# A change to a kernel

A Trainium2 kernel in raw Bass. Each change is traced through the code before it is run; then its result is given, and at the end why.

## The inputs

From the reference program:

~~~python
kernel_name = 'mk_xattn_ffn_d2_seqx_r8_beb0a2'
~~~

The reference program's inputs, by name, type and shape:

~~~text
x: float32 [16, 128, 256]
ctx_512: float32 [16, 128, 64]
L0_ffn_classifier_w: float32 [12, 256]
L0_ffn_e_score_correction_bias: float32 [12]
L0_ffn_gate_w: float32 [8, 128, 256]
L0_ffn_up_w: float32 [8, 128, 256]
L0_ffn_down_w: float32 [8, 256, 128]
L1_xattn_Wq: float32 [2048, 256]
L1_xattn_w_kc_q: float32 [16, 128, 192]
L1_xattn_w_kc_kv: float32 [16, 128, 64]
L1_xattn_W_qr: float32 [16, 192, 64]
L1_xattn_W_kr: float32 [16, 64, 64]
L1_xattn_Wo: float32 [256, 2048]
L1_ffn_w_gate: float32 [1024, 256]
L1_ffn_w_up: float32 [1024, 256]
L1_ffn_w_down: float32 [256, 1024]
~~~

## The kernel

This version passes the check below. Parts that the changes do not touch are left out, as marked.

~~~python
from contextlib import ExitStack
import concourse.bass as bass
import numpy as np
from concourse import mybir
F32 = mybir.dt.float32
F32R = mybir.dt.float32r
BF16 = mybir.dt.bfloat16
U32 = mybir.dt.uint32
ALU = mybir.AluOpType
ACT = mybir.ActivationFunctionType
AX = mybir.AxisListType
B, S, E = 16, 128, 256
CE = 64
# ... lines 14 to 17 left out
KV, G, D = 8, 4, 8
KV4 = KV // 2
PARTS = 3
QROWS = PARTS * KV4 * D
AROWS = QROWS + KV
VCOLS = KV * (D + 1)
# ... lines 24 to 32 left out
def wait(engine, semaphore, value):
    if isinstance(value, int) and value <= 0:
        return
    engine.wait_ge(semaphore, value)
def inside(n, count):
    return not isinstance(n, int) or 0 <= n < count
def spread(ap, axis, count):
    v = ap.unsqueeze(axis)
    shape = list(v.shape)
    shape[axis] = count
    return v.to_broadcast(shape)
def run_of(ap, j, count=4):
    return ap.rearrange("p (j b) s -> p j b s", b=count)[:, j, :, :]
def load_stage(nc, m, d):
    with ExitStack() as scope:
        sem = lambda name: scope.enter_context(nc.semaphore(name))
# ... lines 49 to 51 left out
        parts_made, stats_made, var_made, half_made = sem("parts_made"), sem("stats_made"), sem("var_made"), sem("half_made")
# ... lines 53 to 62 left out
        def _(act):
            act.dma_start(m.ktraw[:, :, :, :], d["ctx_rows"]).then_inc(ctxt_loaded, 16)
            act.dma_start(m.ident[:, :], d["ident"]).then_inc(const_loaded, 16)
            act.dma_start(m.diag[:, :], d["diag"]).then_inc(const_loaded, 16)
            act.dma_start(m.route_bias[:, :], d["route_bias"]).then_inc(const_loaded, 16)
            act.dma_start(m.route_number[:, :], d["route_number"]).then_inc(const_loaded, 16)
            act.dma_start(m.c[:, :, :], d["ctx"]).then_inc(ctx_loaded, 16)
            act.wait_ge(ctxt_loaded, 16)
            for i in range(4):
                act.activation(m.kt[:, 4 * i:4 * i + 4, :, :], m.ktraw[:, 4 * i:4 * i + 4, :, :],
                               ACT.Copy).then_inc(kt_hi, 1)
            act.wait_ge(const_loaded, 64)
            act.activation(m.ident16[:, :], m.ident[:, :], ACT.Copy)
            act.wait_ge(ctx_loaded, 16)
        @block.vector
        def _(dve):
            for i in range(4):
                dve.wait_ge(x_loaded[i], 16)
                for b in range(4 * i, 4 * i + 4):
                    dve.bn_stats(m.parts[:, b, :], m.x[:, b, :]).then_inc(parts_made, 1)
            mean_and_variance(dve, m, parts_made, stats_made)
            for i in range(4):
                dve.wait_ge(kt_hi, i + 1)
                rows = slice(KV4 * D, 2 * KV4 * D)
                dve.tensor_tensor(m.kt[rows, 4 * i:4 * i + 4, :, :], m.ktraw[rows, 4 * i:4 * i + 4, :, :],
                                  m.kt[rows, 4 * i:4 * i + 4, :, :].bitcast(F32), ALU.subtract).then_inc(kt_lo, 1)
        @block.gpsimd
        def _(pool):
            pool.memset(m.minus_half[:, :], -0.5).then_inc(half_made, 1)
            pool.memset(m.eps[:, :], EPS)
# ... lines 93 to 100 stand in the diff
    pool.tensor_scalar(m.var[:, :], m.mv[:, :, 1], EPS, None, ALU.add).then_inc(var_made, 1)
    pool.wait_ge(var_made, 1)
    pool.tensor_tensor(m.rstd[:, :, 0], m.var[:, :], m.minus_half[:, :], ALU.pow).then_inc(var_made, 1)
def grouped_attention(nc, m):
    scale = float(D) ** -0.5
    with ExitStack() as scope:
        sb = lambda name, shape, dt=F32: scope.enter_context(nc.sbuf_tensor(name, shape, dt))
        sem = lambda name: scope.enter_context(nc.semaphore(name))
        y = sb("y", [S, E])
        ysplit = [sb(f"ysplit{i}", [S, 2 * G, PARTS, KV4 * D]) for i in range(2)]
        qt = [sb(f"qt{i}", [AROWS, 2, G, S], F32R) for i in range(2)]
        bd = [sb(f"bd{i}", [AROWS, 2, KV4, S], F32R) for i in range(2)]
        va = [sb(f"va{i}", [S, KV, VCOLS]) for i in range(2)]
        negmax = [sb(f"negmax{i}", [S, G, KV]) for i in range(2)]
        pt = [sb(f"pt{i}", [S, G * S]) for i in range(2)]
        osb = sb("osb", [VCOLS, G * S])
        rec = sb("rec", [S, G, KV])
        att = sb("att", [S, G, KV, D])
# ... lines 119 to 135 stand in the diff
            with engine.Fori(1, B // 2 - 1) as i:
                body(2 * i, 0)
# ... lines 138 to 187 stand in the diff
                    pe.wait_ge(va_made, n + 1)
                    wait(pe, out_kept, n)
                pe.matmul(out_t[0:VCOLS, :], va[par][:, k, :], pt[k % 2][:, :],
# ... lines 191 to 197 stand in the diff
                        t = pe.transpose(q_t[half][0:QROWS, g * S:(g + 1) * S],
                                         ysplit[par][:, 2 * g + half, :, :].rearrange("s p c -> s (p c)"),
                                         m.ident[:, :])
                    t.then_inc(q_turned, 1)
            steps(pe, body)
        @block.scalar
# ... lines 204 to 209 stand in the diff
                        wait(act, weighted, 8 * (n - 1) + k - 1)
                        act.activation(pt[k % 2][:, :], scores_t[k % 2], ACT.Exp, scale=scale).then_inc(exp_made, 1)
                    if k == 0 and inside(n + 1, B):
                        act.wait_ge(y_made, n + 2)
                        wait(act, q_turned, 2 * n)
# ... lines 215 to 234 stand in the diff
                    dve.tensor_scalar(y[:, :], m.x[:, n + 1, :], m.mv[:, n + 1, 0:1], m.rstd[:, n + 1, :],
                                      ALU.subtract, ALU.mult).then_inc(y_made, 1)
                for k in range(KV):
                    if inside(n, B):
                        dve.wait_ge(scored, 8 * n + k + 1)
                        half, g = k // G, k % G
                        if k == 0:
                            wait(dve, max_turned, n - 1)
# ... lines 243 to 278 stand in the diff
                pool.memset(va[i][:, :, :], 0.0).then_inc(va_zero, 1)
            pool.wait_ge(va_zero, 2)
            for i in range(2):
                flat = va[i][:, :, :].rearrange("s k c -> s (k c)")
# ... lines 283 to 292 stand in the diff
                    c = k * (VCOLS + D + 1)
                    t = pool.tensor_copy(flat[:, c:c + D], m.c[:, n, k * D:(k + 1) * D])
                    if k == KV - 1:
                        t.then_inc(va_made, 1)
                split_weights(n)
            def split_weights(n):
                raw = m.wraw[:, :].rearrange("p (n c) -> p n c", n=B)
                split = m.wsplit[:, :, :].rearrange("p a (n c) -> p a n c", n=B)
                pool.tensor_copy(split[:, 0, n, :], raw[:, n, :]).then_inc(w_hi, 1)
                pool.wait_ge(w_hi, n + 1)
                pool.tensor_tensor(split[:, 1, n, :], raw[:, n, :], split[:, 0, n, :].bitcast(F32),
                                   ALU.subtract)
            pool.wait_ge(m.experts_loaded, 64)
            pool.tensor_copy(m.routes[:, 0, :, :], m.routes_raw[:, :, :]).then_inc(routes_hi, 1)
            pool.wait_ge(routes_hi, 1)
            pool.tensor_tensor(m.routes[:, 1, :, :], m.routes_raw[:, :, :], m.routes[:, 0, :, :].bitcast(F32),
                               ALU.subtract)
            body(0, 0)
            body(1, 1)
            with pool.Fori(1, B // 2) as i:
                body(2 * i, 0)
                body(2 * i + 1, 1)
            pool.wait_ge(stats_made, B)
            reciprocal_deviation(pool, m, var_made)
def turn_rows(nc, m, routes=False):
    with ExitStack() as scope:
        sb = lambda name, shape, dt=F32: scope.enter_context(nc.sbuf_tensor(name, shape, dt))
        sem = lambda name: scope.enter_context(nc.semaphore(name))
# ... lines 321 to 324 left out
        pair = lambda part, n: m.yt[:, part, :, :, :].rearrange("p k (n b) s -> p n k b s", b=2)[:, n, :, :, :]
# ... lines 326 to 328 left out
        def steps(engine, body):
            body(0)
            with engine.Fori(1, GROUPS) as j:
                body(j)
            body(GROUPS)
        @block.tensor
        def _(pe):
            def body(j):
                if inside(j, GROUPS):
                    for par in range(2):
                        n = 2 * j + par
                        pe.wait_ge(y_made, 2 * (n + 1))
                        wait(pe, y_lo, n - 1)
                        for k in range(HALVES):
                            for b in range(2):
                                t = pe.transpose(y_ps[par][:, k, b, :], y[par][:, b, k * 128:(k + 1) * 128], m.ident[:, :])
                        t.then_inc(y_turned, 1)
                if routes and inside(j - 1, GROUPS):
                    pe.wait_ge(y_lo, 2 * j)
                    wait(pe, logits_kept, j - 1)
                    for k in range(HALVES):
                        for q, (py, pw) in enumerate(PRODUCTS):
                            t = pe.matmul(logit_ps[0:ROUTES, :], m.routes[:, pw, k, :],
                                          run_of(m.yt[:, py, k, :, :], j - 1).rearrange("p b s -> p (b s)"),
                                          start=(k == 0 and q == 0), stop=(k == HALVES - 1 and q == 2))
                    t.then_inc(logits_made, 1)
            steps(pe, body)
        @block.scalar
        def _(act):
            def body(j):
                if inside(j, GROUPS):
                    for par in range(2):
                        n = 2 * j + par
                        act.wait_ge(y_turned, n + 1)
                        act.activation(pair(0, n), y_ps[par], ACT.Copy).then_inc(y_hi, 1)
                if routes and inside(j - 1, GROUPS):
                    act.wait_ge(logits_made, j)
                    act.activation(m.logits_t[:, j - 1, :], logit_ps[0:ROUTES, :], ACT.Copy).then_inc(logits_kept, 1)
            steps(act, body)
        @block.vector
        def _(dve):
            def normalise(n, par):
                wait(dve, y_turned, n - 1)
                for b in range(2):
                    dve.tensor_scalar(y[par][:, b, :], m.x[:, 2 * n + b, :], m.mv[:, 2 * n + b, 0:1],
                                      m.rstd[:, 2 * n + b, :], ALU.subtract, ALU.mult).then_inc(y_made, 1)
# ... lines 375 to 377 left out
            def body(j):
                if inside(j, GROUPS):
                    normalise(2 * j, 0)
                if inside(j - 1, GROUPS):
                    split(2 * j - 1, 1)
                if inside(j, GROUPS):
                    normalise(2 * j + 1, 1)
                    split(2 * j, 0)
            steps(dve, body)
# ... lines 387 to 391 left out
def choose_routes(dve, m, r, then):
    big = 1e30
    over = lambda v: spread(v, 2, ROUTES)
    then(dve.tensor_reduce(r.total[:, :], r.e[:, :, :], AX.X, ALU.add))
    then(dve.reciprocal(r.total[:, :], r.total[:, :]))
    then(dve.tensor_tensor(r.e[:, :, :], r.e[:, :, :], over(r.total[:, :]), ALU.mult))
    then(dve.tensor_tensor(r.biased[:, :, :], r.e[:, :, :], spread(m.route_bias[:, :], 1, B), ALU.add))
    for k, mask in enumerate((r.first, r.second)):
        then(dve.tensor_reduce(r.best[:, :], r.biased[:, :, :], AX.X, ALU.max))
        then(dve.tensor_tensor(mask[:, :, :], r.biased[:, :, :], over(r.best[:, :]), ALU.is_equal))
        then(dve.scalar_tensor_tensor(out=r.number[:, :, :], in0=mask[:, :, :], scalar=-2.0 * ROUTES,
                                      in1=spread(m.route_number[:, :], 1, B), op0=ALU.mult, op1=ALU.add))
        then(dve.tensor_reduce(r.best[:, :], r.number[:, :, :], AX.X, ALU.min))
        then(dve.tensor_tensor(mask[:, :, :], r.number[:, :, :], over(r.best[:, :]), ALU.is_equal))
        if k == 0:
            then(dve.scalar_tensor_tensor(out=r.biased[:, :, :], in0=mask[:, :, :], scalar=-big,
                                          in1=r.biased[:, :, :], op0=ALU.mult, op1=ALU.add))
    then(dve.tensor_tensor(r.first[:, :, :], r.first[:, :, :], r.second[:, :, :], ALU.add))
    then(dve.scalar_tensor_tensor(out=r.e[:, :, :], in0=r.e[:, :, :], scalar=TOP_SCALE, in1=r.first[:, :, :],
                                  op0=ALU.mult, op1=ALU.mult))
def routed_experts(nc, m, d):
    with ExitStack() as scope:
        sb = lambda name, shape, dt=F32: scope.enter_context(nc.sbuf_tensor(name, shape, dt))
        sem = lambda name: scope.enter_context(nc.semaphore(name))
# ... lines 416 to 433 left out
        gate_ps, up_ps = [m.bank(0), m.bank(2)], [m.bank(1), m.bank(3)]
        down_ps = m.ps[:, 4:6, :].rearrange("s c (b e) -> s (c b) e", b=2)
        weight_ps, mx_ps = m.bank(6), m.ps16[:, 1, 0:CHUNK]
        logit_ps = m.bank(7)[:, 0:B * ROUTES].rearrange("s (b r) -> s b r", b=B)
        w_at = lambda part, c, width: m.wsplit[:, part, c:c + width]
        logits_turned, route, centred, exp_made = sem("logits_turned"), sem("route"), sem("centred"), sem("route_exp")
# ... lines 440 to 444 left out
        x_made, parts_made, stats_made, var_made = (sem(n) for n in ("e_x", "e_parts", "e_stats", "e_var"))
# ... lines 446 to 450 left out
        def steps(engine, step, routes=lambda: None):
            def group(j):
                for x in range(EXPERTS):
                    step(EXPERTS * j + x, j, x)
                    if isinstance(j, int) and x == 0:
                        routes()
            group(0)
            with engine.Fori(1, GROUPS) as j:
                group(j)
            for x in range(3):
                step(UNITS + x, GROUPS, x)
# ... lines 462 to 478 left out
        def _(pe):
            def routes():
                pe.wait_ge(route, ROUTE_STEPS)
                for g in range(GROUPS):
                    wait(pe, w_lo, g)
                    for s in range(4):
                        t = pe.transpose(weight_ps[0:WROWS, s * S:(s + 1) * S], weights[:, 4 * g + s, :],
                                         m.ident[:, :])
# ... lines 487 to 489 left out
            def step(u, j, x):
                par, old = x % 2, 1 - x % 2
# ... lines 492 to 506 left out
                if inside(u - 2, UNITS):
                    expert = (x - 2) % EXPERTS
                    pe.wait_ge(h_lo, u - 1)
                    if expert == 0:
                        wait(pe, x_made, j)
# ... lines 512 to 526 left out
            for b in range(B):
                t = pe.transpose(logit_ps[:, b, :], m.logits_t[:, b // 4, (b % 4) * S:(b % 4 + 1) * S],
                                 m.ident[0:ROUTES, 0:ROUTES])
            t.then_inc(logits_turned, 1)
            steps(pe, step, routes)
        @block.scalar
        def _(act):
            def routes():
                for g in range(GROUPS):
                    act.wait_ge(w_turned, g + 1)
                    act.activation(weights_t[:, g, :], weight_ps[0:WROWS, :], ACT.Copy).then_inc(w_hi, 1)
            def step(u, j, x):
                par, old = x % 2, 1 - x % 2
# ... lines 540 to 543 left out
                if inside(u - 1, UNITS):
                    act.wait_ge(h_made, u)
                    wait(act, down_made, u - 2)
                    act.activation(ht[old][:, 0, :], h[old][:, :], ACT.Copy).then_inc(h_hi, 1)
                if x % 2 == 0 and inside(u - 2, UNITS):
                    c = 4 * j + x // 2
                    act.wait_ge(mx_turned, c)
                    act.activation(m.wq[:, :, :].rearrange("p i (c n) -> p c i n", n=128)[:, c - 1, :, :],
                                   mx_ps.rearrange("p (i n) -> p i n", i=3), ACT.Copy).then_inc(mx_kept, 1)
            act.wait_ge(centred, 1)
            act.activation(r.e[:, :, :], r.biased[:, :, :], ACT.Exp).then_inc(exp_made, 1)
            steps(act, step, routes)
        @block.vector
        def _(dve):
# ... lines 558 to 567 left out
            def step(u, j, x):
                par, old = x % 2, 1 - x % 2
                if inside(u, UNITS):
                    dve.wait_ge(tanh_made, u + 1)
                    wait(dve, inner_made, u - 1)
                    dve.scalar_tensor_tensor(out=gated[par][:, :], in0=tanh[par][:, :], scalar=1.0, in1=gate_ps[par],
                                             op0=ALU.add, op1=ALU.mult).then_inc(gated_made, 1)
# ... lines 575 to 577 left out
                    dve.scalar_tensor_tensor(out=inner[par][:, :], in0=gated[par][:, :], scalar=0.5, in1=up_ps[par],
                                             op0=ALU.mult, op1=ALU.mult).then_inc(inner_made, 1)
                if inside(u - 1, UNITS):
# ... lines 581 to 583 left out
                    dve.tensor_tensor(h[old][:, :], inner[old][:, :], weight_ps, ALU.mult).then_inc(h_made, 1)
                if inside(u, UNITS):
                    (quantise if x % 2 else block_powers)(u, j, x)
                if x == 1 and inside(j - 1, GROUPS):
# ... lines 588 to 590 left out
                    dve.tensor_tensor(group, group, down_ps, ALU.add).then_inc(x_made, 1)
                if x == (4 if inside(j, GROUPS) else 2) and inside(j - 1, GROUPS):
                    dve.wait_ge(x_made, j)
                    carry(dve, m)
                    for s in range(4):
                        dve.bn_stats(m.parts[:, 4 * (j - 1) + s, :], m.x[:, 4 * (j - 1) + s, :]).then_inc(parts_made, 1)
# ... lines 597 to 609 left out
            def quantise(u, j, x):
# ... lines 611 to 616 left out
                then(3, dve.scalar_tensor_tensor(out=shifted[:, :], in0=power[:, :], scalar=big, in1=w,
                                                 op0=ALU.mult, op1=ALU.add))
                then(4, dve.scalar_tensor_tensor(out=w, in0=power[:, :], scalar=-big, in1=shifted[:, :],
                                                 op0=ALU.mult, op1=ALU.add))
# ... lines 621 to 623 left out
            dve.tensor_tensor(r.biased[:, :, :], logit_ps, spread(r.total[:, :], 2, ROUTES), ALU.subtract).then_inc(centred, 1)
            dve.wait_ge(exp_made, 1)
# ... lines 626 to 631 left out
            steps(dve, step, routes)
            mean_and_variance(dve, m, parts_made, stats_made)
        @block.gpsimd
        def _(pool):
            pool.memset(weights[:, :, :], 0.0).then_inc(w_zero, 1)
            pool.tensor_tensor(select[:, :, :], spread(m.ident[0:WROWS, 0:EXPERTS], 2, 128),
                               spread(m.ident[0:WROWS, LO:WROWS], 2, 128), ALU.add).then_inc(selected, 1)
            pool.wait_ge(route, ROUTE_STEPS)
            pool.tensor_tensor(factor[:, :], r.total[:, :], m.rstd[:, :, 0], ALU.mult).then_inc(affine, 1)
            pool.wait_ge(affine, 1)
            pool.tensor_tensor(offset[:, :], factor[:, :], m.mv[:, :, 0], ALU.mult).then_inc(affine, 1)
# ... lines 643 to 645 left out
            pool.tensor_tensor(m.x[:, :, :], m.x[:, :, :], spread(factor[:, :], 2, E), ALU.mult).then_inc(affine, 1)
            pool.wait_ge(affine, 4)
            pool.tensor_tensor(m.x[:, :, :], m.x[:, :, :], spread(offset[:, :], 2, E), ALU.subtract).then_inc(affine_made, 1)
            def step(u, j, x):
                old = 1 - x % 2
                if inside(u, UNITS) and 0 < x < ROTARY_STEPS:
                    pool.wait_ge(rotated, ROTARY_STEPS * j + x)
                if inside(u - 1, UNITS):
                    pool.wait_ge(h_hi, u)
                    pool.tensor_tensor(ht[old][:, 1, :], h[old][:, :], ht[old][:, 0, :].bitcast(F32),
                                       ALU.subtract).then_inc(h_lo, 1)
                if inside(u, UNITS):
                    c, chunk = 4 * j + x // 2, raw[(x // 4) % 2][:, (x // 2) % 2, :].rearrange("p (n c) -> p n c", c=MX)
                    if x % 2 == 0:
                        pool.wait_ge(mx_step, MX_STEPS * c + SCALE_STEPS)
                        pool.tensor_tensor(chunk, chunk, spread(inverse[:, :], 2, MX), ALU.mult).then_inc(mx_divided, 1)
                    else:
                        pool.wait_ge(mx_step, MX_STEPS * (c + 1))
                        wait(pool, mx_turned, c - 1)
                        pool.tensor_tensor(quantised[(x // 2) % 2][:, :].rearrange("p (n c) -> p n c", c=MX), chunk,
                                           spread(scale[:, :], 2, MX), ALU.mult).then_inc(mx_made, 1)
# ... lines 667 to 669 left out
            pool.wait_ge(stats_made, B)
            reciprocal_deviation(pool, m, var_made)
def rotate_context(pool, m, rotated, j, k):
    half = CE // 2
    kvr, kvs, c, kh, kl = (run_of(v[:, :, :], j) for v in (m.kvr, m.kvs, m.c, m.kh, m.kl))
    t, u = run_of(m.ctx_t[:, 0, :, :], j), run_of(m.ctx_t[:, 1, :, :], j)
    if k == 0:
# ... lines 677 to 679 left out
        step = pool.tensor_tensor(kvs[:, :, half:], c[:, :, 0:half], spread(m.kv_sin[:, half:], 1, 4), ALU.mult)
    elif k == 1:
        step = pool.tensor_tensor(kvr, kvr, kvs, ALU.add)
    elif k == 2:
        step = pool.tensor_tensor(t, t, spread(m.kvt_cos[:, :], 1, 4), ALU.mult)
    elif k == 3:
        step = pool.tensor_tensor(u, u, spread(m.kvt_sin[:, :], 1, 4), ALU.mult)
    elif k == 4:
        step = pool.tensor_tensor(t, t, u, ALU.add)
    elif k == 5:
        step = pool.tensor_copy(kh, t)
    elif k == 6:
        step = pool.tensor_tensor(kl, run_of(m.ctx_t[0:CE, 0, :, :], j), run_of(m.kh[0:CE, :, :], j).bitcast(F32),
                                  ALU.subtract)
    step.then_inc(rotated, 1)
def latent_attention(nc, m, d):
    with ExitStack() as scope:
        sb = lambda name, shape, dt=F32: scope.enter_context(nc.sbuf_tensor(name, shape, dt))
        sem = lambda name: scope.enter_context(nc.semaphore(name))
# ... lines 699 to 707 left out
        negmax = [sb(f"l_negmax{i}", [S, 4]) for i in range(2)]
# ... lines 709 to 712 left out
        bank = lambda k: m.bank(k)
# ... lines 714 to 721 left out
        scored, max_made, exp_made, inverted, normed = (
# ... lines 723 to 725 left out
        def steps(engine, step, prepare):
            def pair(i, last=False):
                for k in range(2 * GROUPS):
                    step(2 * GROUPS * i + k, i, k)
                    if k == 1:
                        prepare(2 * i + 1, i, 1)
                    if k == 5 and not last:
                        prepare(2 * i + 2, i + 1, 0)
            prepare(0, 0, 0)
            pair(0)
            with engine.Fori(1, HEADS // 2 - 1) as i:
                pair(i)
            pair(HEADS // 2 - 1, last=True)
            for k in range(4):
                step(STEPS + k, None, k)
# ... lines 741 to 752 left out
        def _(pe):
# ... lines 754 to 768 left out
            def step(n, i, k):
                par = k % 2
                if inside(n, STEPS):
# ... lines 772 to 775 left out
                    for half in range(2):
# ... lines 777 to 781 left out
                        t.then_inc(big[half], 1)
                if inside(n - 1, STEPS):
                    old = 1 - par
# ... lines 785 to 802 left out
                if inside(n - 2, STEPS):
                    j = (k - 2) % GROUPS
                    pe.wait_ge(q_lo, n - 1)
                    wait(pe, exp_made, n - 3)
# ... lines 807 to 811 left out
                    t.then_inc(scored, 1)
                if inside(n - 3, STEPS):
                    old = 1 - par
                    pe.wait_ge(normed, n - 2)
# ... lines 816 to 821 left out
        def _(act):
            def prepare(h, i, par):
                act.wait_ge(a_made, h + 1)
                act.activation(a[par][:, 0, :, :].rearrange("p k c -> p (k c)"), a_ps[:, 0:HALVES * CQ],
                               ACT.Copy).then_inc(a_hi, 1)
                act.wait_ge(b_made, h + 1)
                act.wait_ge(c_made, h + 1)
                act.activation(b[par][:, :, :].rearrange("p k c -> p (k c)"), bc_ps[0:CQH, 0:4 * CE],
                               ACT.Copy).then_inc(b_kept, 1)
                act.activation(m.wc[par * CE:(par + 1) * CE, 0, i, :], bc_ps[par * CE:(par + 1) * CE, 256:512],
                               ACT.Copy).then_inc(c_hi, 1)
            def step(n, i, k):
                par, old = k % 2, 1 - k % 2
                if inside(n - 3, STEPS):
                    act.wait_ge(max_made, n - 2)
# ... lines 837 to 840 left out
                    t.then_inc(exp_made, 1)
                if inside(n - 1, STEPS):
                    act.wait_ge(narrowed, n)
                    wait(act, scored, n - 2)
                    act.activation(qs[old][:, :], q_ps, ACT.Copy).then_inc(q_hi, 1)
                if inside(n - 4, STEPS):
# ... lines 847 to 852 left out
                    act.activation(m.ctxt[head * CE:(head + 1) * CE, which, j * N:(j + 1) * N],
                                   ctx_ps[head * CE:(head + 1) * CE, :], ACT.Copy).then_inc(ctx_kept, 1)
                if inside(n - 3, STEPS):
                    act.wait_ge(p_turned, n - 2)
                    wait(act, ctx_made, n - 4)
                    act.activation(pt[old][:, :], pt_ps, ACT.Copy).then_inc(p_kept, 1)
            steps(act, step, prepare)
        @block.vector
        def _(dve):
# ... lines 862 to 874 left out
            def step(n, i, k):
                par, old = k % 2, 1 - k % 2
# ... lines 877 to 881 left out
                if inside(n - 3, STEPS):
                    dve.wait_ge(exp_made, n - 2)
                    wait(dve, normed, n - 4)
                    dve.reciprocal(inverse[old][:, :], total[old][:, :]).then_inc(inverted, 1)
# ... lines 886 to 893 left out
                if inside(n - 2, STEPS):
                    dve.wait_ge(scored, n - 1)
                    wait(dve, exp_made, n - 3)
                    dve.tensor_reduce(negmax[par][:, :], s_ps[par].rearrange("s (b l) -> s b l", b=4),
                                      AX.X, ALU.max, negate=True).then_inc(max_made, 1)
            steps(dve, step, prepare)
        @block.gpsimd
        def _(pool):
            def step(n, i, k):
                par, old = k % 2, 1 - k % 2
                if inside(n - 3, STEPS):
                    pool.wait_ge(inverted, n - 2)
                    pool.tensor_tensor(p[old][:, :, :], p[old][:, :, :], spread(inverse[old][:, :], 2, S),
                                       ALU.mult).then_inc(normed, 1)
# ... lines 908 to 920 left out
def feed_forward(nc, m, out):
    UNIT = 2.0 ** -6
    F8 = mybir.dt.float8e4
    with ExitStack() as scope:
        sb = lambda name, shape, dt=F32: scope.enter_context(nc.sbuf_tensor(name, shape, dt))
        sem = lambda name: scope.enter_context(nc.semaphore(name))
# ... lines 927 to 929 left out
        parts, mv = sb("f_parts", [S, 4, 6]), sb("f_mv", [S, 4, 2])
# ... lines 931 to 950 left out
        cs_hi, cs_lo, projected, x_mid, parts_made, stats_made, var_made = (
# ... lines 952 to 958 left out
        down_made, x_made, stored = sem("f_down_made"), sem("f_x_made"), sem("f_stored")
# ... lines 960 to 965 left out
        def steps(engine, body):
            for n in range(6):
                body(n, n % 2)
            with engine.Fori(3, B // 2) as i:
                body(2 * i, 0)
                body(2 * i + 1, 1)
            for n in range(B, B + 5):
                body(n, n % 2)
        @block.sync
        def _(sp):
            def store(n):
                sp.wait_ge(x_made, n + 1)
# ... lines 978 to 982 left out
        def _(pe):
# ... lines 984 to 1003 left out
            def body(n, par):
                old = 1 - par
                if inside(n, B):
                    for half in range(2):
                        wait(pe, h_made[half], n)
                        for i, (bank, made) in enumerate(((gate_ps[half], gate_made[half]), (up_ps[half], up_made[half]))):
                            for k in range(HALVES):
                                c = k * FFN + half * 512
                                t = pe.matmul(bank, yqt[:, n, k * S:(k + 1) * S], m.wq[:, i, c:c + 512],
                                              start=(k == 0), stop=(k == 1))
                            t.then_inc(made, 1)
                if inside(n - 3, B):
                    pe.wait_ge(hq_kept, n - 2)
                    wait(pe, x_made, n - 4)
                    for k in range(FFN // 128):
                        t = pe.matmul(down_ps[old], hqt[old][:, k * S:(k + 1) * S], m.wq[:, 2, k * E:(k + 1) * E],
                                      start=(k == 0), stop=(k == FFN // 128 - 1))
                    t.then_inc(down_made, 1)
                if inside(n - 2, B):
                    pe.wait_ge(hq_made, n - 1)
                    wait(pe, hq_kept, n - 2)
                    for k in range(FFN // 128):
                        t = pe.transpose(h_ps[:, k * S:(k + 1) * S], hq[par][:, k * 128:(k + 1) * 128], m.ident16[:, :])
                    t.then_inc(hq_turned, 1)
# ... lines 1028 to 1032 left out
        def _(act):
            def project(j):
                if inside(j, GROUPS):
                    for s in range(4):
                        n = 4 * j + s
                        wait(act, projected, n - 1)
                        act.activation(cs[s % 2][:, 0, :, :], m.ctxt[:, :, :].rearrange("p k (b s) -> p b k s", s=S)[:, n, :, :],
                                       ACT.Copy).then_inc(cs_hi, 1)
                if inside(j - 1, GROUPS):
                    act.wait_ge(yq_turned, j)
                    act.activation(yqt[:, :, :].rearrange("p (j b) s -> p j (b s)", b=4)[:, j - 1, :], y_ps,
                                   ACT.Copy).then_inc(yq_kept, 1)
            def body(n, par):
                if inside(n, B):
                    for half in range(2):
                        act.wait_ge(gate_made[half], n + 1)
                        wait(act, gated_made[half], n)
                        act.activation(tanh[half][:, :], gate_ps[half], ACT.Tanh, scale=0.5).then_inc(tanh_made[half], 1)
                if inside(n - 2, B):
                    act.wait_ge(hq_turned, n - 1)
                    wait(act, down_made, n - 3)
                    act.activation(hqt[par][:, :], h_ps, ACT.Copy).then_inc(hq_kept, 1)
# ... lines 1055 to 1057 left out
        def _(dve):
            def project(j):
                if not inside(j, GROUPS):
                    return
                for i in range(2):
# ... lines 1063 to 1066 left out
                    wait(dve, stats_made, 4 * j)
                    carry(dve, m)
                    for s in range(2 * i, 2 * i + 2):
                        dve.bn_stats(parts[:, s, :], m.x[:, 4 * j + s, :]).then_inc(parts_made, 1)
                dve.wait_ge(parts_made, 4 * j + 4)
# ... lines 1072 to 1074 left out
                for s in range(4):
                    dve.bn_aggr(mv[:, s, :], parts[:, s, :]).then_inc(stats_made, 1)
                dve.wait_ge(var_made, 2 * j + 2)
                dve.wait_ge(stats_made, 4 * j + 4)
                wait(dve, y8_made, j)
                for s in range(4):
                    dve.tensor_scalar(y[:, s, :].rearrange("s (k g d) -> s g k d", k=KV, g=G),
                                      m.x[:, 4 * j + s, :].rearrange("s (g k d) -> s g k d", k=KV, g=G),
                                      mv[:, s, 0:1], rstd[:, s, :], ALU.subtract, ALU.mult).then_inc(y_made, 1)
# ... lines 1084 to 1088 left out
                dve.tensor_tensor(blocks(flat(y8)), blocks(flat(y)), spread(yinverse[:, :], 2, MX),
                                  ALU.mult, saturate=False).then_inc(y8_made, 1)
# ... lines 1091 to 1095 left out
                dve.tensor_tensor(blocks(flat(yq)), blocks(flat(yc)), spread(yscale[:, :], 2, MX),
                                  ALU.mult).then_inc(yq_made, 1)
# ... lines 1098 to 1103 left out
            def gate(n, par, half):
                dve.wait_ge(tanh_made[half], n + 1)
                wait(dve, h_made[half], n)
                dve.scalar_tensor_tensor(out=gated[half][:, :], in0=tanh[half][:, :], scalar=1.0, in1=gate_ps[half],
                                         op0=ALU.add, op1=ALU.mult).then_inc(gated_made[half], 1)
            def combine(n, par, half):
                dve.wait_ge(gated_made[half], n + 1)
                dve.wait_ge(up_made[half], n + 1)
                wait(dve, h8_made, n - 1)
                dve.scalar_tensor_tensor(out=h[par][:, half * 512:(half + 1) * 512], in0=gated[half][:, :], scalar=0.5,
                                         in1=up_ps[half], op0=ALU.mult, op1=ALU.mult).then_inc(h_made[half], 1)
            def body(n, par):
                old = 1 - par
                if inside(n, B):
                    gate(n, par, 0)
                if inside(n - 4, B):
                    dve.wait_ge(down_made, n - 3)
                    dve.tensor_tensor(m.x[:, n - 4, :], m.x[:, n - 4, :], down_ps[par], ALU.add).then_inc(x_made, 1)
                if inside(n, B):
                    combine(n, par, 0)
                    gate(n, par, 1)
                if inside(n - 1, B):
                    dve.wait_ge(h8_made, n)
                    wait(dve, hq_made, n - 2)
                    carry(dve, m)
                    dve.tensor_scalar(hc[old][:, :], h8[old][:, :], 7.5 * UNIT, -7.5 * UNIT,
                                      ALU.min, ALU.max).then_inc(hc_made, 1)
                if inside(n, B):
                    combine(n, par, 1)
                    dve.wait_ge(h_made[0], n + 1)
                    dve.wait_ge(h_made[1], n + 1)
                    wait(dve, hq_made, n - 1)
                    scales(h_step, n, hscale[par], hinverse[par], h[par][:, :])
# ... lines 1137 to 1139 left out
        def _(pool):
# ... lines 1141 to 1158 left out
            def body(n, par):
                old = 1 - par
                if inside(n - 1, B):
                    pool.wait_ge(hc_made, n)
                    wait(pool, hq_turned, n - 2)
                    pool.tensor_tensor(blocks(hq[old][:, :]), blocks(hc[old][:, :]), spread(hscale[old][:, :], 2, MX),
                                       ALU.mult).then_inc(hq_made, 1)
                if inside(n, B):
                    pool.wait_ge(h_step, SCALE_STEPS * (n + 1))
                    wait(pool, hc_made, n - 1)
                    pause()
                    pool.tensor_tensor(blocks(h8[par][:, :]), blocks(h[par][:, :]), spread(hinverse[par][:, :], 2, MX),
                                       ALU.mult, saturate=False).then_inc(h8_made, 1)
            project_steps(pool, project)
            steps(pool, body)
class Memory:
# ... lines 1175 to 1178 left out
        self.ident = sb("ident", [128, 128])
        self.diag = sb("diag", [AROWS, KV])
        self.parts = sb("parts", [S, B, 6])
# ... lines 1182 to 1198 left out
        self.ps = scope.enter_context(nc.psum_tensor("ps", [128, 6, 512], F32))
        self.ps16 = scope.enter_context(nc.psum_tensor("ps16", [128, 2, 1024], BF16))
    def bank(self, k):
        return self.ps[:, k, :] if k < 6 else self.ps16[:, k - 6, :].bitcast(F32)
# ... lines 1203 to 1211 left out
                m.kt = sb("kt", [AROWS, B, 2, S], F32R)
# ... lines 1213 to 1231 left out
    return (np.repeat(f(angle.astype(np.float64)).astype(np.float32), 2, axis=1) for f in (np.sin, np.cos))
def shape_constants():
    diag = np.zeros((AROWS, 2, KV4), np.float32)
    for part in range(PARTS):
        for k in range(KV4):
            diag[(part * KV4 + k) * D:(part * KV4 + k + 1) * D, :, k] = 1.0
    for half in range(2):
# ... lines 1239 to 1296 left out
~~~

## The check

Each version is built for the chip and then run in the instruction-level simulator with its race detector on. The run must end, and the outputs must be finite and agree with the reference within bounds. A version can fail by a data race, a semaphore race, a deadlock, NaN or inf, wrong values, a read of memory that it has not written, or a refusal by the build. The simulator fills memory that was never written with NaN and refuses most reads of bytes that still belong to an earlier tile.

## Change 1, to the kernel above

~~~diff
--- before.py
+++ after.py
@@ -93,8 +93,8 @@
             pool.wait_ge(stats_made, B)
             pool.wait_ge(half_made, 1)
             reciprocal_deviation(pool, m, var_made)
-def mean_and_variance(dve, m, parts_made, stats_made):
-    for b in range(B):
+def mean_and_variance(dve, m, parts_made, stats_made, sequences=range(B)):
+    for b in sequences:
         dve.wait_ge(parts_made, b + 1)
         dve.bn_aggr(m.mv[:, b, :], m.parts[:, b, :]).then_inc(stats_made, 1)
 def reciprocal_deviation(pool, m, var_made):
@@ -119,17 +119,19 @@
         bank = lambda k: m.bank(k)
         scores_t = [bank(0), bank(1)]
         scores = [bank(3), bank(2)]
-        maxima_t, out_t, q_t, out_s = bank(2), bank(4), [bank(5), bank(6)], bank(7)
+        out_t, q_t, out_s = bank(4), [bank(5), bank(6)], bank(7)
+        maxima_t = bank(5)
         w_hi, routes_hi = sem("w_hi"), sem("routes_hi")
         y_made, y_hi, y_split = sem("y_made"), sem("y_hi"), sem("y_split")
         q_turned, q_kept_a, q_kept_v = sem("q_turned"), sem("q_kept_a"), sem("q_kept_v")
         bd_made, va_zero, va_made = sem("bd_made"), sem("va_zero"), sem("va_made")
-        scored, max_made, max_turned, max_kept = sem("scored"), sem("max_made"), sem("max_turned"), sem("max_kept")
+        scored, max_made, max_turned = sem("scored"), sem("max_made"), sem("max_turned")
+        max_kept_a, max_kept_v = sem("max_kept_a"), sem("max_kept_v")
         scored_t, exp_made, weighted = sem("scored_t"), sem("exp_made"), sem("weighted")
         out_kept, out_turned, normed, rec_made, x_made, parts_made, stats_made, var_made = (
             sem(n) for n in ("out_kept", "out_turned", "normed", "rec_made", "x_made", "parts_made1", "stats_made1", "var_made1"))
         block = scope.enter_context(nc.Block())
-        def steps(engine, body):
+        def steps(engine, body, last=lambda: None):
             body(-1, 1)
             body(0, 0)
             body(1, 1)
@@ -138,50 +140,55 @@
                 body(2 * i + 1, 1)
             body(B - 2, 0)
             body(B - 1, 1)
+            last()
             body(B, 0)
+            body(B + 1, 1)
         @block.tensor
         def _(pe):
             def body(n, par):
                 old = 1 - par
-                for k in range(KV):
-                    if inside(n, B):
+                if inside(n - 1, B):
+                    pe.wait_ge(max_made, 8 * n)
+                    wait(pe, q_kept_a, n + 1 if inside(n, B) else n)
+                    for g in range(G):
+                        t = pe.transpose(maxima_t[0:KV, g * S:(g + 1) * S], negmax[old][:, g, :], m.ident[:, :])
+                    t.then_inc(max_turned, 1)
+                for k in range(KV + 1):
+                    if inside(n, B) and k < KV:
+                        half, g = k // G, k % G
                         if k == 0:
                             pe.wait_ge(q_kept_a, n + 1)
+                            pe.wait_ge(bd_made, 2 * n + 1)
+                        if k == G:
                             pe.wait_ge(q_kept_v, n + 1)
-                            pe.wait_ge(bd_made, n + 1)
-                        if k == 1:
-                            wait(pe, max_kept, n)
+                            pe.wait_ge(bd_made, 2 * n + 2)
                         wait(pe, max_made, 8 * n + k - 1)
-                        half, g = k // G, k % G
                         pe.matmul(scores[k % 2], qt[par][0:QROWS, half, g, :],
                                   bd[par][0:QROWS, half, :, :].rearrange("p k t -> p (k t)"),
                                   start=True, stop=True).then_inc(scored, 1)
-                    if inside(n - 1, B):
-                        half, j = k // KV4, k % KV4
-                        if k == 0:
-                            pe.wait_ge(max_kept, n)
-                        wait(pe, exp_made, 8 * (n - 1) + k - 1)
-                        pe.matmul(scores_t[k % 2], bd[old][:, half, j, :],
+                    if k == 0 and inside(n - 2, B):
+                        turn_output(n - 2, par)
+                    if inside(n - 1, B) and k > 0:
+                        half, j = (k - 1) // KV4, (k - 1) % KV4
+                        if j == 0:
+                            pe.wait_ge(max_kept_a if half == 0 else max_kept_v, n)
+                        wait(pe, exp_made, 8 * (n - 1) + k - 2)
+                        pe.matmul(scores_t[(k - 1) % 2], bd[old][:, half, j, :],
                                   qt[old][:, half, :, :].rearrange("p g s -> p (g s)"),
                                   start=True, stop=True).then_inc(scored_t, 1)
-                        if k > 0:
-                            product(n - 1, old, k - 1)
+                        if k > 1:
+                            product(n - 1, old, k - 2)
+                    if k == KV - 2 and inside(n + 1, B):
+                        turn_queries(n + 1, old)
                 if inside(n - 1, B):
                     product(n - 1, old, KV - 1)
-                if inside(n + 1, B):
-                    turn_queries(n + 1, old)
-                if inside(n, B):
-                    pe.wait_ge(max_made, 8 * n + 8)
-                    for g in range(G):
-                        t = pe.transpose(maxima_t[0:KV, g * S:(g + 1) * S], negmax[par][:, g, :], m.ident[:, :])
-                    t.then_inc(max_turned, 1)
-                if inside(n - 1, B):
-                    pe.wait_ge(out_kept, n)
-                    wait(pe, normed, n - 1)
-                    for g in range(G):
-                        t = pe.transpose(out_s[:, g * VCOLS:(g + 1) * VCOLS], osb[:, g * S:(g + 1) * S],
-                                         m.ident[0:VCOLS, 0:VCOLS])
-                    t.then_inc(out_turned, 1)
+            def turn_output(n, par):
+                pe.wait_ge(out_kept, n + 1)
+                wait(pe, normed, n)
+                for g in range(G):
+                    t = pe.transpose(out_s[:, g * VCOLS:(g + 1) * VCOLS], osb[:, g * S:(g + 1) * S],
+                                     m.ident[0:VCOLS, 0:VCOLS])
+                t.then_inc(out_turned, 1)
             def product(n, par, k):
                 pe.wait_ge(exp_made, 8 * n + k + 1)
                 if k == 0:
@@ -191,7 +198,8 @@
                           start=(k == 0), stop=(k == KV - 1)).then_inc(weighted, 1)
             def turn_queries(n, par):
                 pe.wait_ge(y_split, n + 1)
-                wait(pe, q_kept_a, n)
+                wait(pe, max_kept_a, n - 1)
+                wait(pe, max_kept_v, n - 1)
                 wait(pe, q_kept_v, n)
                 for half in range(2):
                     for g in range(G):
@@ -204,6 +212,14 @@
         def _(act):
             def body(n, par):
                 old = 1 - par
+                if inside(n - 2, B):
+                    act.wait_ge(weighted, 8 * n - 8)
+                    wait(act, out_turned, n - 2)
+                    act.activation(osb[:, :], out_t[0:VCOLS, :], ACT.Copy).then_inc(out_kept, 1)
+                if inside(n - 1, B):
+                    act.wait_ge(max_turned, n)
+                    act.activation(qt[old][QROWS:AROWS, 0, :, :].rearrange("p g s -> p (g s)"), maxima_t[0:KV, :],
+                                   ACT.Copy).then_inc(max_kept_a, 1)
                 for k in range(KV):
                     if inside(n - 1, B):
                         act.wait_ge(scored_t, 8 * (n - 1) + k + 1)
@@ -215,20 +231,20 @@
                         act.activation(ysplit[old][:, :, 0:2, :].bitcast(F32R),
                                        spread(y[:, :].rearrange("s (a c) -> s a c", a=2 * G), 2, 2),
                                        ACT.Copy).then_inc(y_hi, 1)
-                if inside(n - 1, B):
-                    act.wait_ge(weighted, 8 * n)
-                    wait(act, out_turned, n - 1)
-                    act.activation(osb[:, :], out_t[0:VCOLS, :], ACT.Copy).then_inc(out_kept, 1)
-                if inside(n + 1, B):
-                    act.wait_ge(q_turned, 2 * n + 3)
-                    wait(act, scored_t, 8 * n)
-                    act.activation(qt[old][0:QROWS, 0, :, :].rearrange("p g s -> p (g s)"), q_t[0][0:QROWS, :],
-                                   ACT.Copy).then_inc(q_kept_a, 1)
+                    if k == KV - 2 and inside(n + 1, B):
+                        act.wait_ge(q_turned, 2 * n + 3)
+                        wait(act, scored_t, 8 * (n - 1) + KV4)
+                        act.activation(qt[old][0:QROWS, 0, :, :].rearrange("p g s -> p (g s)"), q_t[0][0:QROWS, :],
+                                       ACT.Copy).then_inc(q_kept_a, 1)
             steps(act, body)
         @block.vector
         def _(dve):
             def body(n, par):
                 old = 1 - par
+                if inside(n - 1, B):
+                    dve.wait_ge(max_turned, n)
+                    dve.tensor_copy(qt[old][QROWS:AROWS, 1, :, :].rearrange("p g s -> p (g s)"),
+                                    maxima_t[0:KV, :]).then_inc(max_kept_v, 1)
                 if inside(n + 1, B):
                     wait(dve, y_hi, n + 1)
                     wait(dve, y_split, n + 1)
@@ -243,36 +259,38 @@
                         dve.tensor_reduce(negmax[par][:, g, half * KV4:(half + 1) * KV4],
                                           scores[k % 2].rearrange("s (k t) -> s k t", k=KV4),
                                           AX.X, ALU.max, negate=True).then_inc(max_made, 1)
-                    if k == 3 and inside(n + 1, B):
+                    if 1 <= k <= 4 and inside(n - 2, B):
+                        finish(n - 2, k - 1)
+                    if k == 2 and inside(n + 1, B):
                         dve.wait_ge(y_hi, n + 2)
                         dve.wait_ge(y_made, n + 2)
                         dve.tensor_tensor(ysplit[old][:, :, 2, :], y[:, :].rearrange("s (a c) -> s a c", a=2 * G),
                                           ysplit[old][:, :, 0, :],
                                           ALU.subtract).then_inc(y_split, 1)
-                if inside(n, B):
-                    dve.wait_ge(max_turned, n + 1)
-                    dve.tensor_copy(qt[par][QROWS:AROWS, :, :, :].rearrange("p h g s -> p h (g s)"),
-                                    spread(maxima_t[0:KV, :], 1, 2)).then_inc(max_kept, 1)
                 if inside(n + 1, B):
                     dve.wait_ge(q_turned, 2 * n + 4)
                     wait(dve, scored_t, 8 * n)
                     dve.tensor_copy(qt[old][0:QROWS, 1, :, :].rearrange("p g s -> p (g s)"),
                                     q_t[1][0:QROWS, :]).then_inc(q_kept_v, 1)
-                if inside(n - 1, B):
-                    o = out_s[:, 0:G * VCOLS].rearrange("s (g k d) -> s g k d", g=G, k=KV)
-                    dve.wait_ge(out_turned, n)
+            def finish(n, part):
+                o = out_s[:, 0:G * VCOLS].rearrange("s (g k d) -> s g k d", g=G, k=KV)
+                if part == 0:
+                    dve.wait_ge(out_turned, n + 1)
                     dve.reciprocal(rec[:, :, :], o[:, :, :, D]).then_inc(rec_made, 1)
-                    dve.wait_ge(rec_made, n)
-                    wait(dve, x_made, n - 1)
+                elif part == 1:
+                    dve.wait_ge(rec_made, n + 1)
+                    wait(dve, x_made, n)
                     dve.tensor_tensor(att[:, :, :, :], o[:, :, :, 0:D],
                                       spread(rec[:, :, :], 3, D), ALU.mult).then_inc(normed, 1)
-                    dve.wait_ge(normed, n)
-                    dve.tensor_tensor(m.x[:, n - 1, :], m.x[:, n - 1, :],
+                elif part == 2:
+                    dve.wait_ge(normed, n + 1)
+                    dve.tensor_tensor(m.x[:, n, :], m.x[:, n, :],
                                       att[:, :, :, :].rearrange("s g k d -> s (g k d)"), ALU.add).then_inc(x_made, 1)
-                    dve.wait_ge(x_made, n)
-                    dve.bn_stats(m.parts[:, n - 1, :], m.x[:, n - 1, :]).then_inc(parts_made, 1)
-            steps(dve, body)
-            mean_and_variance(dve, m, parts_made, stats_made)
+                else:
+                    dve.wait_ge(x_made, n + 1)
+                    dve.bn_stats(m.parts[:, n, :], m.x[:, n, :]).then_inc(parts_made, 1)
+            steps(dve, body, lambda: mean_and_variance(dve, m, parts_made, stats_made, range(B - 2)))
+            mean_and_variance(dve, m, parts_made, stats_made, range(B - 2, B))
         @block.gpsimd
         def _(pool):
             for i in range(2):
@@ -283,10 +301,11 @@
                 pool.memset(flat[:, D::VCOLS + D + 1], 1.0).then_inc(va_zero, 1)
             pool.wait_ge(va_zero, 4)
             def body(n, par):
-                wait(pool, scored_t, 8 * (n - 1))
-                pool.tensor_tensor(bd[par][:, :, :, :], spread(m.kt[:, n, :, :].bitcast(F32), 2, KV4),
-                                   m.diag[0:AROWS, :].rearrange("p (h k) -> p h k", h=2).unsqueeze(3)
-                                   .to_broadcast([AROWS, 2, KV4, S]), ALU.mult).then_inc(bd_made, 1)
+                for half in range(2):
+                    wait(pool, scored_t, 8 * (n - 2) + KV4 * (half + 1))
+                    pool.tensor_tensor(bd[par][:, half, :, :], spread(m.kt[:, n, half, :].bitcast(F32), 1, KV4),
+                                       m.diag[0:AROWS, half * KV4:(half + 1) * KV4].unsqueeze(2)
+                                       .to_broadcast([AROWS, KV4, S]), ALU.mult).then_inc(bd_made, 1)
                 wait(pool, weighted, 8 * (n - 1))
                 flat = va[par][:, :, :].rearrange("s k c -> s (k c)")
                 for k in range(KV):
~~~

### Trace

1. The hunks in order.
 - `mean_and_variance` gains `sequences`.
 - `maxima_t` moves from bank 2 to bank 5, which is also `q_t[0]`; `max_kept` becomes `max_kept_a` and `max_kept_v`.
 - `steps` gains `last()` and `body(B + 1, 1)`.
 - PE: maxima transposes move to the next body's head, `scores_t` is shifted by one k, `turn_queries` moves to k=6, and `turn_output` runs two bodies late at k=0.
 - ACT: the `osb` copy and a half-0 maxima copy go to the head; the query copy goes to k=6.
 - DVE: the half-1 maxima copy goes to the head, `finish` is spread over k=1..4, and `y_split` is at k=2.
 - Pool: `bd` is built in two halves, with two `bd_made` increments per sequence.

2. Trip coverage. B=16, so the bodies are -1, 0, 1, the loop i=1..6 (n=2..13), then 14, 15, 16, 17. A loop variable makes every `inside` true, and n-2 is 0..11 while n+1 is at most 14, so that is legal. Sequence 15 gets scores in body 15, `scores_t` in 16, and `turn_output` and `finish` in 17. In body 17 `inside(n - 1, B)` is false for 16, so no extra wait appears.

3. Bank 5, writer against readers. In body n the head waits `max_made` 8n and `q_kept_a` n+1, so ACT has emptied the queries of n. At n=5 that is 40 and 6; at n=16 the value is 16, all that exists. `turn_queries(n + 1)` at k=6 then overwrites the maxima of n-1. It waits `max_kept_a` and `max_kept_v` at n, which the heads of body n supply. Body 0 has no head, but `turn_queries(1)` follows the k=0 wait `q_kept_a` 1. Bank 6 has `q_kept_v` n+1. Each write of bank 5 is ordered after both readers.

4. Do the two readers of `maxima_t` conflict? ACT has `act.wait_ge(max_turned, n)` and a read of `maxima_t[0:KV, :]`; DVE has the same wait and reads the same bytes. Neither waits for the other. They are both reads, so no value depends on their order. The Trainium skill's PSUM page says that ScalarE and VectorE reads of one bank and quadrant collide on the chip, even read against read. They can overlap: DVE is at its head, and ACT has only the `osb` copy before it. The printed lines leave this open. It is a hazard on hardware, and it counts here only if the detector flags two reads.

5. Banks 2 and 3. The removed `wait(pe, max_kept, n)` guarded the maxima in bank 2, which are gone. Scores k waits `max_made` 8n+k-1, so the reduce of k-2 is done. k=0 needs 8n-1, and for n≥1 the head already gave 8n.

6. `scores_t` and products. At k=1..8 the index is p=k-1, with the wait `exp_made` 8(n-1)+p-1, so exp p-2 has freed its bank. `product` p runs at k=p+2, and p=7 after the loop. Exp p waits `weighted` 8(n-1)+p-1, meaning product p-2, already issued. Bank 4 is restarted by product 0 after `out_kept` n-1. ACT gives that at its head once `weighted` is 8n-8. The transposes placed between products write banks 5, 6 and 7, so the accumulation in bank 4 keeps its bits.

7. `turn_output(n - 2)`. It waits `out_kept` n-1 and `normed` n-2. In body 2 these are 1 and 0; in body 17, 16 and 15. ACT's `osb` overwrite waits `out_turned` n-2, issued in body n-1. DVE `finish` part 0 waits `out_turned` n-1, given at PE k=0 after scores 0. PE scores 2 needs only `max_made` 8n+1, the reduce at k=0. No cycle.

8. `qt` reuse, queries. ACT writes half 0 for n+1 at k=6 after `scored_t` 8(n-1)+4. The four half-0 readers of n-1 are then done, and the scores that read it were earlier matmuls; the skill's TensorE page says that MATMULs complete in program order. At n=5 the value is 36. At n=0 it is -4, skipped for fresh memory. DVE writes half 1 after `scored_t` 8n.

9. `qt` rows 96:104. For n-1 the old readers belong to n-3. ACT passed `scored_t` 8(n-2)+8 in body n-1; DVE passed 8(n-2) at the end of body n-2. The first reads wait `max_kept_a` n at j=0 of half 0 and `max_kept_v` n at half 1, and both halves are written. The ACT operand starts at SBUF partition 96 with PSUM partition 0 as input, the shift that DVE made before. ScalarE may read PSUM and write SBUF; the Trainium skill does not say that the start partitions must match.

10. `bd`. The Pool shapes are `[AROWS, 4, S]` for all three operands: `kt` half unsqueezed at 1, `diag` columns 0:4 or 4:8 unsqueezed at 2. The waits are `scored_t` 8(n-2)+4 and +8: at n=2, 4 and 8, the readers of sequence 0's halves. PE waits `bd_made` 2n+1 at k=0 and 2n+2 at k=4, so 31 and 32 at n=15. `scores_t` for n-1 comes after both waits in body n-1. Pool's later `weighted` 8(n-1) needs products of n-2, which run in body n-1 with `va_made` n-1 already given.

11. Query chain for a deadlock. Is PE k=6 stuck on `y_split` n+2? DVE gives it at k=2 after `y_hi` n+2; ACT gives that after exp 0, which needs `scored_t` from PE k=1. DVE reaches k=2 after scores 2, which PE issues before k=6. ACT's query copy follows exp 6, which needs PE k=7, and PE waits for the copy only at the next head. In body -1 the waits are `q_turned` 1 on ACT and 2 on DVE, both produced by PE k=6.

12. Maxima input. `negmax[old]` is read at the head of n. DVE writes the other buffer, and returns to this one only after `max_turned`, by `wait(dve, max_turned, n - 1)`. The path closes.

13. `finish` and statistics. `rec` is rewritten after `out_turned` n+1, which PE issued after `normed` n, so its last reader is done. `att` waits `x_made` n; `bn_stats` waits `x_made` n+1. `last()` runs after body 15, whose `finish` covered sequence 13, so `parts_made` is 14, what `range(B - 2)` needs. The old `mv` values are last read for `y` of 15 in body 14, which waits `y_made` 16. The final call covers 14 and 15; `stats_made` reaches 16 for Pool.

14. Weighing. Every writer-reader pair is ordered, the counts agree at the first, middle and last trips, and the wait graph has no cycle. The riskiest new access is the shared bank 5; for its writes, `wait(pe, max_kept_a, n - 1)` with `wait(pe, max_kept_v, n - 1)` and the head wait on `q_kept_a` close it. What remains open is the unordered ACT and DVE read pair of step 4, a possible bank conflict that changes no value in program semantics. The forecast is a pass, with a bank conflict as the main alternative.

Verdict before the run: it passes the check (chance of passing: 66 in 100).

### Result

The version failed with a data race.

~~~text
PsumBankConflict: PSUM bank conflict (core 0): Activation READ(ps) and the earlier DVE READ(ps) both use PSUM bank 5, partitions 0-31, and nothing orders them: the earlier instruction is DVE instruction #51 and engine Activation is only synchronized with DVE instructions through #49.
Prior Instruction I-1034 : DVE TensorCopy wait:S[max_turned]>=1 out=[dt.float32r@qt0_set+98816:[[1024, 8], [1, 512]]] in=[dt.float32@ps_set+2560:[[3072, 8], [1, 512]]]  update:S[max_kept_v]++1
Current Instruction I-733 : ACT Activation wait:S[max_turned]>=1 out=[dt.float32r@qt0_set+98304:[[1024, 8], [1, 512]]] in=[dt.float32@ps_set+2560:[[3072, 8], [1, 512]], 0, 1, 0] func=ActivationFunctionType.Copy  update:S[max_kept_a]++1
~~~

## Trying a fix

Step 4 already found this fault. Its two head copies of `maxima_t` are the message's I-733 on ACT and I-1034 on DVE, both waiting only for `max_turned` 1. Bank 5 needs one copy ordered behind the other; `max_kept_a`, already incremented by ACT, can supply that.

~~~diff
--- before.py
+++ after.py
@@ -244,4 +244,5 @@
                 if inside(n - 1, B):
                     dve.wait_ge(max_turned, n)
+                    dve.wait_ge(max_kept_a, n)
                     dve.tensor_copy(qt[old][QROWS:AROWS, 1, :, :].rearrange("p g s -> p (g s)"),
                                     maxima_t[0:KV, :]).then_inc(max_kept_v, 1)
~~~

DVE now reads bank 5 only after ACT's copy n. ACT's next read there is behind `q_turned`, whose PE transposes wait for `max_kept_v`. ACT's head needs products and output turns issued in PE body n-1, so no cycle forms. Increment n+1 of `max_kept_a` needs `max_made` 8(n+1), which DVE makes after this wait. The other printed bank reads stay on one engine; a fault hidden by this early stop remains the main risk. Chance of passing: 88 in 100.

The patched version passed the check.

The pass confirms that `dve.wait_ge(max_kept_a, n)` cures the conflict without a deadlock; the patched version was not run on a chip. The two head copies of `maxima_t` no longer overlap, and DVE's also stands behind ACT's `osb` copy. "The other printed bank reads stay on one engine" holds for `grouped_attention` but not for the whole kernel: in `feed_forward`, ACT and DVE both read `gate_ps`, ordered by `tanh_made`. "ACT's next read there is behind `q_turned`" fails in body 15, which turns no queries. ACT's next read of bank 5 is then the copy in body 16, whose PE transposes wait for `max_made` 128, made by DVE after its copy in body 15.

## Why change 1 failed

The rule that decides the case is in the Trainium skill's PSUM page: two engines on one bank and 32-partition quadrant need an order between them, reads against reads included. The original kernel read the maxima once, on DVE, with `spread(maxima_t[0:KV, :], 1, 2)`, so no second reader existed.

A chip would be harmed if the reads overlap: the page measured ScalarE-read with VectorE-read raising `PSUM_COLLISION`, status 1004, with mostly wrong data for colliding readers.

The trace in hindsight. Step 4 found the exact pair, then misjudged it. "They are both reads, so no value depends on their order" speaks only of order, while the harm lies in overlap: by the page cited in the next sentence, colliding reads mostly get wrong data. "The printed lines leave this open" is false: in body 1 both copies have only `max_turned` 1 as their own wait. ACT's `osb` copy, which the step placed ahead, is skipped there because `inside(-1, B)` is false, and nothing printed in either stream makes one reader wait for the other.

The step also made the outcome depend on whether the detector flags reads, although the rule includes them. Step 14 repeated the error by weighing the pair as changing no value and forecasting a pass. Step 3's claim, that writes of bank 5 follow both readers, holds but does not order the readers. The patched version leaves those write waits as they are and adds the missing order between the readers.

To carry over. When one PSUM read is split between ScalarE and VectorE, look for an order between the two readers, by a wait of one on the other or through a third engine; a shared wait on the TensorE producer does not order them, and read against read in one bank and quadrant is still a conflict.
